# A change to a kernel

A Trainium2 kernel in raw Bass. Each change is traced through the code before it is run; then its result is given, and at the end why.

## The inputs

The reference program's inputs, by name, type and shape:

~~~text
L0_attn_a_x: float32 [16, 256, 128]
L0_attn_a_w_qkv: float32 [384, 128]
L0_attn_a_b_qkv: float32 [384]
L0_attn_a_w_out: float32 [128, 128]
L0_attn_a_b_out: float32 [128]
L0_attn_a_omega: float32 [2, 16, 8, 32]
L0_attn_a_quad_nodes: float32 [2]
L0_attn_a_quad_weights: float32 [2]
L0_attn_b_ln_g: float32 [128]
L0_attn_b_ln_b: float32 [128]
L0_attn_b_in_proj_w: float32 [512, 128]
L0_attn_b_conv_w: float32 [256, 1, 4]
L0_attn_b_conv_b: float32 [256]
L0_attn_b_x_proj_w: float32 [40, 256]
L0_attn_b_dt_proj_w: float32 [256, 8]
L0_attn_b_dt_proj_b: float32 [256]
L0_attn_b_A_log: float32 [256, 16]
L0_attn_b_D: float32 [256]
L0_attn_b_out_proj_w: float32 [128, 256]
L0_attn_b_glu_w: float32 [256, 128]
L0_attn_b_glu_b: float32 [256]
L0_ffn_w_gate: float32 [352, 128]
L0_ffn_w_up: float32 [352, 128]
L0_ffn_w_down: float32 [128, 352]
~~~

## The kernel

This version passes the check below. Parts that the changes do not touch are left out, as marked.

~~~python
from contextlib import ExitStack
import concourse.bass as bass
from concourse import mybir
ALU = mybir.AluOpType
ACT = mybir.ActivationFunctionType
AXIS = mybir.AxisListType
F32 = mybir.dt.float32
BF16 = mybir.dt.bfloat16
U32 = mybir.dt.uint32
P = 128
C = 128
BATCH, SEQ = 16, 256
SEQS = 2
TILES = SEQS * SEQ // P
TOK = SEQS * SEQ
GROUPS = BATCH // SEQS
HEADS, HD = 16, 8
NODES, FEAT = 2, 32
PAIRS = HEADS // 2
PH = NODES * FEAT
CHUNKS = SEQ // P
HID = 352
FP4_BLOCK = 16
HCH = [(0, 128), (128, 128), (256, 96)]
INNER, STATES, TAPS, RANK = 256, 16, 4, 8
DT = INNER // P
SLOTS = SEQS * PAIRS
PARTS = 3
BC = 2 * STATES
LN_EPS = 1e-5
EXP_LOW, EXP_HIGH = 2.0611536224385579e-09, 4.8516519540979028e+08
EXPONENT = 0x7F800000
ROUND = 1.5 * 2.0 ** 22
assert SLOTS == STATES
class Group:
    def __init__(self, register, offset):
        self.register, self.offset = register, offset
    def times(self, factor, plus):
        constant = self.offset * factor + plus
        return constant if self.register is None else self.register * factor + constant
class Events:
    def __init__(self, sem, per_group, unit):
        self.sem, self.per_group, self.unit = sem, per_group, unit
    def at(self, group, n):
        return group.times(self.per_group * self.unit, (2 * self.per_group + n) * self.unit)
def build(nc, x_in, w_qkv_t, b_qkv, w_out_t, b_out, omega_t, nodes, weights, ln_g, ln_b, in_w,
# ... lines 47 to 49 left out
    def sb(name, shape, dtype=F32):
        return ctx.enter_context(nc.sbuf_tensor(name, shape, dtype))
    def sem(name):
        return ctx.enter_context(nc.semaphore(name))
    every_event = []
    def events(name, per_group, unit=1):
        e = Events(sem(name), per_group, unit)
        every_event.append(e)
        return e
    with ctx:
        bank = ctx.enter_context(nc.psum_tensor("bank", [P, 8, 512], F32))
# ... lines 61 to 63 left out
        spread = sb("spread", [PARTS * BC, BC, P], BF16)
        minus_half = sb("minus_half", [P, P])
        plus_half = sb("plus_half", [P, 1])
        wqkv = sb("wqkv", [P, 3 * C])
# ... lines 68 to 89 left out
        bglu = sb("bglu", [P, 2])
        wscale = sb("wscale", [P, (6 * P + HID) // FP4_BLOCK, 2])
        magic = sb("magic", [P, 2 * HID])
        wgate = sb("wgate", [P, HID])
        wup = sb("wup", [P, HID])
        wdown = sb("wdown", [P, 3, C])
        xa = sb("xa", [P, TILES, C])
        xab = sb("xab", [P, TILES, C])
# ... lines 98 to 100 left out
        qk_sq = sb("qk_sq", [P, TILES, 2 * C])
        rnorm = sb("rnorm", [P, TILES * 2 * HEADS])
        vext = sb("vext", [P, TILES, HEADS, HD + 1])
        znt = sb("znt", [P, SEQS, 2, SEQ])
# ... lines 105 to 138 left out
        x4 = sb("x4", [P, TILES, C])
        wnat = state[:].rearrange("p s k t -> p (s k t)")[:, 0:6 * P + HID]
        wround = read[:].rearrange("p s k t -> p (s k t)")[:, 0:6 * P + HID]
        taps = s_diag
        loaded = sem("weights_loaded")
# ... lines 144 to 152 left out
            def __init__(self, name):
                self.stats = sb(name + "_stats", [P, TILES, 6])
                self.mean_var = sb(name + "_mv", [P, TILES, 2])
                self.rstd = sb(name + "_rstd", [P, TILES])
                self.counted = events(name + "_counted", 1)
                self.var = events(name + "_var", 1)
                self.eps = events(name + "_eps", 1)
                self.dev = events(name + "_rstd_ready", 1)
                self.normed = events(name + "_normed", TILES)
        class Quant:
            def __init__(self, name, n):
                self.n, self.blocks = n, n // FP4_BLOCK
                self.scale = sb(name + "_scale", [P, self.blocks])
                self.inv = sb(name + "_inv", [P, self.blocks])
                self.rounded = sb(name + "_rounded", [P, n])
                self.magic = magic[:, 0:n]
        class Ffn:
            def __init__(self, name):
                self.norm = Norm(name + "_ln")
                self.xq = sb(name + "_xq", [P, TILES * C])
                self.xqt = sb(name + "_xqt", [P, TOK])
                self.quant_x = Quant(name + "_qx", TILES * C)
                self.tanh = sb(name + "_tanh", [P, 2, HID])
                self.h = sb(name + "_h", [P, 2, HID])
                self.hq = sb(name + "_hq", [P, 2, HID])
                self.ht = sb(name + "_ht", [P, 2, 3, P])
                self.quant_h = Quant(name + "_qh", 2 * HID)
                self.steps = events(name + "_vector_steps", 7 + 2 * 8)
                self.x_rounded = events(name + "_x_rounded", 1)
                self.xq_done = events(name + "_xq", 1)
                self.xt_ps = events(name + "_xt_in_psum", 1)
                self.xt = events(name + "_xt", 1)
                self.gu_ps = events(name + "_gate_up_in_psum", 2)
                self.tanh_done = events(name + "_tanh", 2)
                self.gu_used = events(name + "_gate_up_used", 2)
                self.h_rounded = events(name + "_h_rounded", 2)
                self.hq_done = events(name + "_hq", 2)
                self.ht_ps = events(name + "_ht_in_psum", 2)
                self.ht_done = events(name + "_ht", 2)
                self.down_ps = events(name + "_down_in_psum", 1)
                self.result = events(name + "_result", 1)
        norm_a = Norm("a_ln")
        norm_o = Norm("b_outer_ln")
        norm_i = Norm("b_inner_ln")
        ffn_a = Ffn("a_ffn")
        ffn_b = Ffn("b_ffn")
        x_loaded = events("x_loaded", 1, 16)
        stored = events("stored", 1, 16)
        residual = events("a_residual_plus_bias", 1)
        xnt_ps = events("a_xnt_in_psum", 1)
        xnt = events("a_xnt", 1)
        qkv_ps = events("a_qkv_in_psum", TILES)
        qk_done = events("a_qk_biased", TILES)
        v_done = events("a_v_biased", TILES)
        squared = events("a_squared", TILES)
        sumsq = events("a_sum_of_squares", 1)
        sumsq_max = events("a_sum_guarded", 1)
        rnorm_done = events("a_rnorm", 1)
        zn_done = events("a_zn", SEQS)
        znt_ps = events("a_znt_in_psum", SEQS)
        znt_done = events("a_znt", SEQS)
        proj_ps = events("a_proj_in_psum", SLOTS)
        exp_done = events("a_exp", SLOTS)
        sq_done = events("a_proj_squared", SLOTS)
        clipped = events("a_exp_clipped", SLOTS)
        feat_done = events("a_features", SLOTS)
        s_ps = events("a_scores_in_psum", SLOTS)
        s_diag_done = events("a_scores_masked", SLOTS)
        s_cross_done = events("a_scores_cross", SLOTS)
        ctx_ps = events("a_context_in_psum", SLOTS)
        den_steps = events("a_denominator_steps", 2 * SEQS)
        att_done = events("a_attention", SEQS)
        att_t_ps = events("a_attention_t_in_psum", 1)
        att_t_done = events("a_attention_t", 1)
        proj_out_ps = events("a_out_proj_in_psum", 1)
        x1_done = events("a_x1", 1)
        x2_done = ffn_a.result
        xskip_done = events("b_x_plus_skip", 1)
        xnt_b_ps = events("b_xnt_in_psum", 1)
        xnt_b_done = events("b_xnt", 1)
        conv_ps = events("b_conv_in_psum", DT)
        half_x_done = events("b_half_x", DT)
        tanh_x_done = events("b_tanh_x", DT)
        u_done = events("b_u", DT)
        z_ps = events("b_z_in_psum", DT)
        tanh_z_done = events("b_tanh_z", DT)
        silu_z_done = events("b_silu_z", DT)
        xdbl_ps = events("b_x_dbl_in_psum", 1)
        rank_done = events("b_rank_rows", 1)
        hi_done = events("b_bc_high", 1)
        rest1_done = events("b_bc_rest", 1)
        mid_done = events("b_bc_middle", 1)
        mid2_done = events("b_bc_middle_below", 1)
        rest2_done = events("b_bc_rest_of_rest", 1)
        parts_done = events("b_bc_parts", 1)
        dt_ps = events("b_dt_in_psum", DT)
        dt_abs_done = events("b_dt_abs", DT)
        dt_pos_done = events("b_dt_positive", DT)
        dt_exp_done = events("b_dt_exp", 1)
        dt_log_done = events("b_dt_log", 1)
        dt_done = events("b_dt", 1)
        dtu_done = events("b_dtu", 1)
        bc_ps = events("b_bc_spread_in_psum", STATES)
        decay_done = events("b_decay", STATES)
        c_row_done = events("b_c_row", STATES)
# ... lines 258 to 273 left out
        def tiles_of(dram, group):
            start = group.times(TILES, 0)
            rows = dram[start:start + TILES] if group.register is None else dram[bass.ds(start, TILES)]
            return rows.rearrange("j p c -> p j c")
        def turns(engine, body):
            body(Group(None, 0), Group(None, -1), True, False)
            with engine.Fori(1, GROUPS) as i:
                body(Group(i, 0), Group(i, -1), True, True)
            body(Group(None, GROUPS), Group(None, GROUPS - 1), False, True)
        carried = sem("waits_carried")
        def carry_wait(engine):
            engine.sem_inc(carried, 1)
        block = ctx.enter_context(nc.Block())
        @block.sync
        def _(sp):
            def load(dst, src):
                sp.dma_start(dst, src).then_inc(loaded, 16)
                loaded_n[0] += 16
            for e in every_event:
                sp.sem_inc(e.sem, 2 * e.per_group * e.unit)
            load(wnat[:, 0:2 * P].rearrange("p (k c) -> p k c", k=2),
                 w_gate[0:2 * P].rearrange("(k p) c -> p k c", p=P))
            load(wnat[0:HID - 2 * P, 2 * P:3 * P], w_gate[2 * P:HID])
            load(wnat[:, 3 * P:5 * P].rearrange("p (k c) -> p k c", k=2),
                 w_up[0:2 * P].rearrange("(k p) c -> p k c", p=P))
            load(wnat[0:HID - 2 * P, 5 * P:6 * P], w_up[2 * P:HID])
            load(wnat[:, 6 * P:], w_down)
            load(wqkv[:], w_qkv_t)
# ... lines 302 to 329 left out
            def body(ga, gb, with_a, with_b):
                if with_a:
                    sp.wait_ge(norm_a.normed.sem, norm_a.normed.at(ga, 0))
                    carry_wait(sp)
                    sp.wait_ge(residual.sem, residual.at(ga, 0))
                    carry_wait(sp)
                    sp.dma_start(xa[:], tiles_of(x_tiles, ga)).then_inc(x_loaded.sem, 16)
                if with_b:
                    sp.wait_ge(ffn_b.result.sem, ffn_b.result.at(gb, 1))
                    carry_wait(sp)
                    sp.dma_start(tiles_of(out_tiles, gb), x4[:]).then_inc(stored.sem, 16)
            turns(sp, body)
            sp.wait_ge(stored.sem, stored.at(Group(None, GROUPS), 0))
        @block.gpsimd
        def _(pool):
            n = 0
            for tile, value in ((ident, 0.0), (causal, 1.0), (stack_id, 0.0), (minus_half, -0.5),
                                (plus_half, 0.5)):
                pool.memset(tile[:], value).then_inc(built, 1)
# ... lines 349 to 366 left out
                             ).then_inc(built, 1)
            n += 1
            pool.wait_ge(loaded, loaded_n[0])
            pool.tensor_scalar(root2s[:], node[:], 0.0, 2.0, ALU.max, ALU.mult).then_inc(built, 1)
            pool.tensor_scalar(minus_s[:], node[:], -1.0, 0.0, ALU.mult, ALU.add).then_inc(built, 1)
            pool.tensor_scalar(scale_f[:], scale_f[:], 0.0, 1.0, ALU.max, ALU.mult).then_inc(
                built, 1)
            n += 3
            pool.wait_ge(built, n)
            pool.tensor_tensor(root2s[:], root2s[:], plus_half[:], ALU.pow).then_inc(built, 1)
            pool.tensor_tensor(scale_f[:], scale_f[:], plus_half[:], ALU.pow).then_inc(built, 1)
            n += 2
            pool.wait_ge(built, n)
            pool.tensor_scalar(scale_f[:], scale_f[:], 1.0 / FEAT, 0.0, ALU.mult, ALU.add
                               ).then_inc(built, 1)
            n += 1
            assert n == BUILT
            pool.wait_ge(built, n)
            def deviation(norm, group):
                pool.wait_ge(norm.var.sem, norm.var.at(group, 1))
                carry_wait(pool)
                pool.tensor_scalar(norm.rstd[:], norm.mean_var[:, :, 1], LN_EPS, 1.0,
                                               ALU.add, ALU.mult).then_inc(norm.eps.sem, 1)
                pool.wait_ge(norm.eps.sem, norm.eps.at(group, 1))
                pool.tensor_tensor(norm.rstd[:], norm.rstd[:], minus_half[:, 0:TILES],
                                               ALU.pow).then_inc(norm.dev.sem, 1)
            def scale_hidden(f, group, pair):
                q = f.quant_h
                pool.wait_ge(f.h_rounded.sem, f.h_rounded.at(group, pair + 1))
                pool.wait_ge(f.ht_ps.sem, f.ht_ps.at(group, pair))
                pool.tensor_tensor(
                    blocks(f.hq[:].rearrange("p t n -> p (t n)")),
                    blocks(q.rounded[:]), across(q.scale[:], q.blocks), ALU.mult).then_inc(
                        f.hq_done.sem, 1)
            def body(ga, gb, with_a, with_b):
                if with_a:
                    deviation(norm_a, ga)
                    pool.wait_ge(x_loaded.sem, x_loaded.at(ga, 1))
                    pool.tensor_tensor(
                        xab[:], xa[:], bout[:].unsqueeze(1).broadcast_to([P, TILES, C]), ALU.add).then_inc(
                            residual.sem, 1)
                if with_b:
                    deviation(norm_o, gb)
                    pool.wait_ge(norm_o.normed.sem, norm_o.normed.at(gb, TILES))
                    pool.tensor_tensor(xskip[:], x2[:], skip[:], ALU.add).then_inc(
                        xskip_done.sem, 1)
                    deviation(norm_i, gb)
                if with_a:
                    pool.wait_ge(sumsq.sem, sumsq.at(ga, 1))
                    carry_wait(pool)
                    pool.tensor_scalar(rnorm[:], rnorm[:], 1e-24, 1.0, ALU.max,
                                                    ALU.mult).then_inc(sumsq_max.sem, 1)
                    pool.wait_ge(sumsq_max.sem, sumsq_max.at(ga, 1))
                    pool.tensor_tensor(rnorm[:], rnorm[:], minus_half[:], ALU.pow).then_inc(
                        rnorm_done.sem, 1)
                if with_b:
                    pool.wait_ge(dt_log_done.sem, dt_log_done.at(gb, 1))
                    pool.wait_ge(dt_pos_done.sem, dt_pos_done.at(gb, DT))
                    pool.tensor_tensor(dt[:], dt_abs[:], dt_pos[:], ALU.add).then_inc(
                        dt_done.sem, 1)
                    pool.wait_ge(dt_done.sem, dt_done.at(gb, 1))
                    pool.wait_ge(u_done.sem, u_done.at(gb, DT))
                    pool.tensor_tensor(dtu[:], dt[:], u[:], ALU.mult).then_inc(dtu_done.sem, 1)
                    for s in range(STATES):
                        pool.wait_ge(state_done.sem, state_done.at(gb, s + 1))
                        pool.wait_ge(c_row_done.sem, c_row_done.at(gb, s + 1))
                        pool.wait_ge(y_ps.sem, y_ps.at(gb, s - 1))
                        pool.tensor_tensor(
                            read[:, s % 2], state[:, s % 2],
                            c_row[:, s % 2].unsqueeze(1).broadcast_to([P, DT, TOK]), ALU.mult).then_inc(
                                read_done.sem, 1)
                    pool.wait_ge(y_skip_done.sem, y_skip_done.at(gb, DT))
                    pool.wait_ge(silu_z_done.sem, silu_z_done.at(gb, DT))
                    pool.tensor_tensor(y[:], y[:], silu_z[:], ALU.mult).then_inc(y_done.sem, 1)
                if with_a:
                    deviation(ffn_a.norm, ga)
                if with_b:
                    deviation(ffn_b.norm, gb)
                for pair in range(2):
                    if with_a:
                        scale_hidden(ffn_a, ga, pair)
                    if with_b:
                        scale_hidden(ffn_b, gb, pair)
            turns(pool, body)
        @block.scalar
        def _(act):
            act.wait_ge(loaded, loaded_n[0])
            act.activation(neg_a[:], neg_a[:], ACT.Exp).then_inc(exp_a, 1)
            act.wait_ge(turned, 1)
            act.activation(wgate[:], bank[:, 0, 0:HID], ACT.Copy).then_inc(copied, 1)
            act.activation(wup[:], bank[:, 1, 0:HID], ACT.Copy).then_inc(copied, 1)
            act.activation(wdown[:, 0:2], bank[:, 2, 0:2 * P].rearrange("p (k c) -> p k c", c=P),
                           ACT.Copy, scale=0.5).then_inc(copied, 1)
            act.activation(wdown[0:96, 2], bank[0:96, 2, 2 * P:3 * P], ACT.Copy, scale=0.5
                           ).then_inc(copied, 1)
            for k in range(DT):
                act.activation(taps_t[:, k], bank[:, 3 + k].rearrange("p (t c) -> p t c", c=P),
                               ACT.Copy).then_inc(copied, 1)
            def features_in(ga, s):
                act.wait_ge(proj_ps.sem, proj_ps.at(ga, s + 1))
                act.wait_ge(feat_done.sem, feat_done.at(ga, s - 1))
                act.activation(expf[:, s % 2], bank[:, 0], ACT.Exp,
                                           bias=minus_s[:], scale=root2s[:]).then_inc(
                                               exp_done.sem, 1)
                act.activation(sqf[:, s % 2], bank[:, 0], ACT.Square).then_inc(sq_done.sem, 1)
            def decay_in(gb, s):
                if s == 0:
                    act.wait_ge(dt_done.sem, dt_done.at(gb, 1))
                act.wait_ge(state_done.sem, state_done.at(gb, s - 1))
                for k in range(DT):
                    last = act.activation(
                        decay[:, s % 2, k, :, 1:],
                        dt[:, k].rearrange("p (b t) -> p b t", b=SEQS)[:, :, 1:], ACT.Exp,
                        scale=neg_a[:, k, s:s + 1])
                last.then_inc(decay_done.sem, 1)
            def c_out(gb, s):
                act.wait_ge(bc_ps.sem, bc_ps.at(gb, s + 1))
                act.wait_ge(read_done.sem, read_done.at(gb, s - 1))
                act.activation(c_row[:, s % 2], bank[:, 5], ACT.Copy).then_inc(c_row_done.sem, 1)
            def cross(ga, s):
                act.wait_ge(s_diag_done.sem, s_diag_done.at(ga, s + 1))
                act.wait_ge(ctx_ps.sem, ctx_ps.at(ga, s - 1))
                act.activation(
                    s_cross[:, s % 2], bank[:, 1:3, CHUNKS * P:(CHUNKS + 1) * P], ACT.Copy).then_inc(
                        s_cross_done.sem, 1)
            def ffn_tanh(f, group, pair):
                act.wait_ge(f.gu_ps.sem, f.gu_ps.at(group, pair + 1))
                act.wait_ge(f.gu_used.sem, f.gu_used.at(group, pair))
                act.activation(f.tanh[:], bank[:, 0:2, 0:HID], ACT.Tanh, scale=0.5).then_inc(
                    f.tanh_done.sem, 1)
            def ffn_ht(f, group, pair):
                act.wait_ge(f.ht_ps.sem, f.ht_ps.at(group, pair + 1))
                act.activation(f.ht[:, :, 0:2],
                               bank[:, 4:6, 0:2 * P].rearrange("p b (k t) -> p b k t", t=P), ACT.Copy)
                act.activation(f.ht[0:96, :, 2], bank[0:96, 4:6, 2 * P:3 * P], ACT.Copy).then_inc(
                    f.ht_done.sem, 1)
            def body(ga, gb, with_a, with_b):
                if with_a:
                    act.wait_ge(xnt_ps.sem, xnt_ps.at(ga, 1))
                    act.activation(xnt_a[:], bank[:, 0], ACT.Copy).then_inc(xnt.sem, 1)
                if with_b:
                    act.wait_ge(xnt_b_ps.sem, xnt_b_ps.at(gb, 1))
                    act.activation(
                        xnt_b[:, :, TAPS - 1:], bank[:, 5].rearrange("p (b t) -> p b t", b=SEQS),
                        ACT.Identity, scale=lng[:], bias=lnb[:]).then_inc(xnt_b_done.sem, 1)
                if with_a:
                    for t in range(TILES):
                        act.wait_ge(qk_done.sem, qk_done.at(ga, t + 1))
                        act.activation(qk_sq[:, t], qk[:, t], ACT.Square).then_inc(squared.sem, 1)
                if with_b:
                    for k in range(DT):
                        act.wait_ge(conv_ps.sem, conv_ps.at(gb, k + 1))
                        act.activation(half_x[:, k], bank[:, 6 + k], ACT.Identity,
                                                      scale=0.5, bias=convb[:, k:k + 1]).then_inc(
                                                          half_x_done.sem, 1)
                        act.activation(tanh_x[:, k], bank[:, 6 + k], ACT.Tanh,
                                                      scale=0.5, bias=convb[:, k:k + 1]).then_inc(
                                                          tanh_x_done.sem, 1)
                    for k in range(DT):
                        act.wait_ge(z_ps.sem, z_ps.at(gb, k + 1))
                        act.activation(tanh_z[:, k], bank[:, 5 + k], ACT.Tanh,
                                                      scale=0.5).then_inc(tanh_z_done.sem, 1)
                if with_a:
                    for b in range(SEQS):
                        act.wait_ge(znt_ps.sem, znt_ps.at(ga, b + 1))
                        act.activation(
                            znt[:, b], bank[:, b].rearrange("p (k t) -> p k t", k=2), ACT.Copy).then_inc(
                                znt_done.sem, 1)
                    features_in(ga, 0)
                if with_b:
                    act.wait_ge(xdbl_ps.sem, xdbl_ps.at(gb, 1))
                    act.activation(rank[96:96 + RANK], bank[96:96 + RANK, 7],
                                                ACT.Copy).then_inc(rank_done.sem, 1)
                    act.activation(bc_parts[:], bank[0:96, 7], ACT.Copy).then_inc(hi_done.sem, 1)
                    act.wait_ge(rest1_done.sem, rest1_done.at(gb, 1))
                    act.activation(bc_parts[32:64], bc_rest[32:64], ACT.Copy).then_inc(
                        mid_done.sem, 1)
                    act.activation(bc_parts[64:96], bc_rest[64:96], ACT.Copy).then_inc(
                        mid2_done.sem, 1)
                    act.wait_ge(rest2_done.sem, rest2_done.at(gb, 1))
                    act.activation(bc_parts[64:96], bc_rest[64:96], ACT.Copy).then_inc(
                        parts_done.sem, 1)
                    for k in range(DT):
                        act.wait_ge(dt_ps.sem, dt_ps.at(gb, k + 1))
                        act.activation(dt_abs[:, k], bank[:, 5 + k], ACT.Abs,
                                                      bias=bdt[:, k:k + 1]).then_inc(
                                                          dt_abs_done.sem, 1)
                    act.wait_ge(dt_abs_done.sem, dt_abs_done.at(gb, DT))
                    act.activation(dt_abs[:], dt_abs[:], ACT.Exp, scale=-1.0).then_inc(
                        dt_exp_done.sem, 1)
                    act.wait_ge(dt_exp_done.sem, dt_exp_done.at(gb, 1))
                    act.activation(dt_abs[:], dt_abs[:], ACT.Ln, bias=1.0).then_inc(
                        dt_log_done.sem, 1)
                    decay_in(gb, 0)
                    c_out(gb, 0)
                for s in range(SLOTS):
                    if s + 1 < SLOTS:
# ... lines 564 to 573 left out
                if with_b:
                    act.wait_ge(mix_ps.sem, mix_ps.at(gb, 1))
                    act.activation(mix_t[:], bank[:, 4], ACT.Gelu).then_inc(gelu_done.sem, 1)
                    act.wait_ge(glu_ps.sem, glu_ps.at(gb, 1))
                    act.activation(gate_t[:], bank[:, 6], ACT.Tanh, scale=0.5,
                                                     bias=bglu[:, 1:2]).then_inc(
                                                         gate_tanh_done.sem, 1)
# ... lines 581 to 602 left out
        def _(dve):
            n = 0
            def step(instruction):
                nonlocal n
                n += 1
                instruction.then_inc(derived, 1)
                dve.wait_ge(derived, n)
# ... lines 610 to 614 left out
            wq = wnat
            nb = (6 * P + HID) // FP4_BLOCK
            scale, inv = wscale[:, :, 0], wscale[:, :, 1]
            step(dve.tensor_reduce(scale, blocks(wq), AXIS.X, ALU.max, apply_absolute_value=True))
            step(dve.tensor_scalar(scale, scale, 1.0 / 6.0, 1e-12, ALU.mult, ALU.max))
            step(dve.reciprocal(inv, scale))
            step(dve.tensor_tensor(blocks(wq), blocks(wq), across(inv, nb), ALU.mult))
            step(dve.tensor_scalar(wround.bitcast(U32), wq.bitcast(U32), EXPONENT, None,
                                   ALU.bitwise_and))
            step(dve.tensor_scalar(wround, wround, 1.0, ROUND, ALU.max, ALU.mult))
            step(dve.tensor_tensor(wq, wq, wround, ALU.add))
            step(dve.tensor_tensor(wq, wq, wround, ALU.subtract))
            step(dve.tensor_tensor(blocks(wq), blocks(wq), across(scale, nb), ALU.mult))
            for k in range(DT):
                for t in range(TAPS):
                    step(dve.tensor_scalar(taps[:, k, t], win[:, k], convw[:, k, t:t + 1], None,
                                           ALU.mult))
            assert n == DERIVED
            dve.tensor_scalar(convb[:], convb[:], 0.5, None, ALU.mult).then_inc(scaled, 1)
            dve.tensor_scalar(wmix[:], wmix[:], 0.5, None, ALU.mult).then_inc(scaled, 1)
            dve.tensor_scalar(bglu[:, 1:2], bglu[:, 1:2], 0.5, None, ALU.mult).then_inc(scaled, 1)
            dve.wait_ge(exp_a, 1)
            dve.tensor_scalar(neg_a[:], neg_a[:], -1.0, None, ALU.mult).then_inc(scaled, 1)
            dve.wait_ge(built, BUILT)
            def statistics(norm, group, src):
                for t in range(TILES):
                    last = dve.bn_stats(norm.stats[:, t], src[:, t])
                last.then_inc(norm.counted.sem, 1)
                dve.wait_ge(norm.counted.sem, norm.counted.at(group, 1))
                carry_wait(dve)
                for t in range(TILES):
                    last = dve.bn_aggr(norm.mean_var[:, t], norm.stats[:, t])
                last.then_inc(norm.var.sem, 1)
            def normalise(norm, group, src, dst):
                dve.wait_ge(norm.dev.sem, norm.dev.at(group, 1))
                for t in range(TILES):
                    dve.tensor_scalar(
                        dst[:, t], src[:, t], norm.mean_var[:, t, 0:1], norm.rstd[:, t:t + 1],
                        ALU.subtract, ALU.mult).then_inc(norm.normed.sem, 1)
            def round_fp4(f, group, q, values, guard, n):
                step = f.steps
                dve.tensor_reduce(q.scale[:], blocks(values), AXIS.X, ALU.max,
                                  apply_absolute_value=True).then_inc(step.sem, 1)
                dve.wait_ge(step.sem, step.at(group, n + 1))
                dve.tensor_scalar(q.scale[:], q.scale[:], 1.0 / 6.0, guard, ALU.mult, ALU.max
                                  ).then_inc(step.sem, 1)
                dve.wait_ge(step.sem, step.at(group, n + 2))
                dve.reciprocal(q.inv[:], q.scale[:]).then_inc(step.sem, 1)
                dve.wait_ge(step.sem, step.at(group, n + 3))
                dve.tensor_tensor(blocks(values), blocks(values), across(q.inv[:], q.blocks),
                                  ALU.mult).then_inc(step.sem, 1)
                dve.wait_ge(step.sem, step.at(group, n + 4))
                dve.tensor_scalar(q.magic.bitcast(U32), values.bitcast(U32), EXPONENT, None,
                                  ALU.bitwise_and).then_inc(step.sem, 1)
                dve.wait_ge(step.sem, step.at(group, n + 5))
                dve.tensor_scalar(q.magic, q.magic, 1.0, ROUND, ALU.max, ALU.mult
                                  ).then_inc(step.sem, 1)
                dve.wait_ge(step.sem, step.at(group, n + 6))
# ... lines 673 to 675 left out
            def ffn_input(f, group):
                norm = f.norm
                dve.wait_ge(norm.normed.sem, norm.normed.at(group, TILES))
                q = f.quant_x
                round_fp4(f, group, q, f.xq[:], 1e-12, 0).then_inc(f.x_rounded.sem, 1)
                dve.wait_ge(f.x_rounded.sem, f.x_rounded.at(group, 1))
                dve.tensor_tensor(blocks(f.xq[:]), blocks(q.rounded[:]),
                                                across(q.scale[:], q.blocks), ALU.mult).then_inc(
                                                    f.xq_done.sem, 1)
            def hidden(f, group, pair):
                dve.wait_ge(f.tanh_done.sem, f.tanh_done.at(group, pair + 1))
                dve.scalar_tensor_tensor(f.h[:], f.tanh[:], 1.0, bank[:, 0:2, 0:HID], ALU.add,
                                         ALU.mult).then_inc(f.steps.sem, 1)
                dve.wait_ge(f.steps.sem, f.steps.at(group, 7 + 8 * pair + 1))
                dve.tensor_tensor(f.h[:], f.h[:], bank[:, 2:4, 0:HID], ALU.mult).then_inc(
                    f.gu_used.sem, 1)
                dve.wait_ge(f.gu_used.sem, f.gu_used.at(group, pair + 1))
                dve.wait_ge(f.hq_done.sem, f.hq_done.at(group, pair))
                round_fp4(f, group, f.quant_h,
                                         f.h[:].rearrange("p t n -> p (t n)"), 2e-12, 8 + 8 * pair).then_inc(
                                             f.h_rounded.sem, 1)
            def ffn_result(f, group, x_src, dst, n_bank):
                dve.wait_ge(f.down_ps.sem, f.down_ps.at(group, 1))
                dve.tensor_tensor(
                    dst[:], bank[:, n_bank].rearrange("p (t c) -> p t c", c=C), x_src[:], ALU.add).then_inc(
                        f.result.sem, 1)
            def features(ga, s):
                dve.wait_ge(exp_done.sem, exp_done.at(ga, s + 1))
                dve.tensor_scalar(expf[:, s % 2], expf[:, s % 2], EXP_LOW, EXP_HIGH,
                                             ALU.max, ALU.min).then_inc(clipped.sem, 1)
                dve.wait_ge(clipped.sem, clipped.at(ga, s + 1))
                dve.wait_ge(sq_done.sem, sq_done.at(ga, s + 1))
                dve.wait_ge(s_ps.sem, s_ps.at(ga, s - 1))
                dve.scalar_tensor_tensor(feat[:, s % 2], expf[:, s % 2], scale_f[:],
                                                      sqf[:, s % 2], ALU.mult, ALU.mult).then_inc(
                                                          feat_done.sem, 1)
            def drive(gb, s):
                dve.wait_ge(bc_ps.sem, bc_ps.at(gb, s + 1))
                dve.wait_ge(read_done.sem, read_done.at(gb, s - 1))
                dve.tensor_tensor(
                    state[:, s % 2], dtu[:], bank[:, 4].unsqueeze(1).broadcast_to([P, DT, TOK]),
                    ALU.mult).then_inc(drive_done.sem, 1)
            def scan(gb, s):
                dve.wait_ge(decay_done.sem, decay_done.at(gb, s + 1))
                dve.wait_ge(drive_done.sem, drive_done.at(gb, s + 1))
                dve.tensor_tensor_scan(
                    state[:, s % 2].rearrange("p k t -> p (k t)"),
                    decay[:, s % 2].rearrange("p k b t -> p (k b t)"),
                    state[:, s % 2].rearrange("p k t -> p (k t)"), 0.0, ALU.mult, ALU.add).then_inc(
                        state_done.sem, 1)
            def mask(ga, s):
                dve.wait_ge(s_ps.sem, s_ps.at(ga, s + 1))
                dve.wait_ge(ctx_ps.sem, ctx_ps.at(ga, s - 1))
                dve.tensor_tensor(
                    s_diag[:, s % 2].rearrange("p (h k) t -> p h k t", h=2),
                    bank[:, 1:3, 0:CHUNKS * P].rearrange("p h (k t) -> p h k t", t=P),
                    causal[:].unsqueeze(1).unsqueeze(1).broadcast_to([P, 2, CHUNKS, P]), ALU.mult).then_inc(
                        s_diag_done.sem, 1)
            def attention_out(ga, b):
                dve.wait_ge(ctx_ps.sem, ctx_ps.at(ga, PAIRS * (b + 1)))
                o = bank[:, 3, 0:CHUNKS * HEADS * (HD + 1)].rearrange("p (h e) -> p h e", e=HD + 1)
                dve.tensor_scalar(rden[:], o[:, :, HD], 1e-6, None, ALU.max
                                  ).then_inc(den_steps.sem, 1)
                dve.wait_ge(den_steps.sem, den_steps.at(ga, 2 * b + 1))
                dve.reciprocal(rden[:], rden[:]).then_inc(den_steps.sem, 1)
                dve.wait_ge(den_steps.sem, den_steps.at(ga, 2 * b + 2))
                dve.tensor_tensor(
                    att[:, CHUNKS * b:CHUNKS * (b + 1)].rearrange("p k (h d) -> p (k h) d", d=HD),
                    o[:, :, 0:HD], rden[:].unsqueeze(2).broadcast_to([P, CHUNKS * HEADS, HD]),
                    ALU.mult).then_inc(att_done.sem, 1)
            def body(ga, gb, with_a, with_b):
                if with_a:
                    dve.wait_ge(x_loaded.sem, x_loaded.at(ga, 1))
                    statistics(norm_a, ga, xa)
                if with_b:
                    dve.wait_ge(x2_done.sem, x2_done.at(gb, 1))
                    statistics(norm_o, gb, x2)
                if with_a:
                    normalise(norm_a, ga, xa, xn_a)
                if with_b:
                    normalise(norm_o, gb, x2, skip)
                    dve.wait_ge(norm_o.normed.sem, norm_o.normed.at(gb, TILES))
                    statistics(norm_i, gb, skip)
                    normalise(norm_i, gb, skip, xn_b)
                if with_a:
                    for t in range(TILES):
                        dve.wait_ge(qkv_ps.sem, qkv_ps.at(ga, t + 1))
                        dve.tensor_tensor(qk[:, t], bank[:, 1 + t, 0:2 * C],
                                                     bqkv[:, 0:2 * C], ALU.add).then_inc(
                                                         qk_done.sem, 1)
                        dve.tensor_tensor(
                            vext[:, t, :, 0:HD],
                            bank[:, 1 + t, 2 * C:3 * C].rearrange("p (h d) -> p h d", d=HD),
                            bqkv[:, 2 * C:].rearrange("p (h d) -> p h d", d=HD), ALU.add).then_inc(
                                v_done.sem, 1)
                    dve.wait_ge(squared.sem, squared.at(ga, TILES))
                    dve.tensor_reduce(
                        rnorm[:], qk_sq[:].rearrange("p t (h d) -> p (t h) d", d=HD), AXIS.X,
                        ALU.add).then_inc(sumsq.sem, 1)
                if with_b:
                    for k in range(DT):
                        dve.wait_ge(half_x_done.sem, half_x_done.at(gb, k + 1))
                        dve.wait_ge(tanh_x_done.sem, tanh_x_done.at(gb, k + 1))
                        dve.scalar_tensor_tensor(u[:, k], tanh_x[:, k], 1.0,
                                                           half_x[:, k], ALU.add, ALU.mult).then_inc(
                                                               u_done.sem, 1)
                if with_a:
                    dve.wait_ge(rnorm_done.sem, rnorm_done.at(ga, 1))
                    dve.wait_ge(qk_done.sem, qk_done.at(ga, TILES))
                    for b in range(SEQS):
                        rows = slice(CHUNKS * b, CHUNKS * (b + 1))
                        cols = slice(CHUNKS * 2 * HEADS * b, CHUNKS * 2 * HEADS * (b + 1))
                        v = qk[:, rows].rearrange("p t (h d) -> p (t h) d", d=HD)
                        dve.tensor_tensor(
                            v, v, rnorm[:, cols].unsqueeze(2).broadcast_to(
                                [P, CHUNKS * 2 * HEADS, HD]), ALU.mult).then_inc(zn_done.sem, 1)
                if with_b:
                    for k in range(DT):
                        dve.wait_ge(tanh_z_done.sem, tanh_z_done.at(gb, k + 1))
                        dve.scalar_tensor_tensor(
                            silu_z[:, k], tanh_z[:, k], 1.0, bank[:, 5 + k], ALU.add, ALU.mult).then_inc(
                                silu_z_done.sem, 1)
                    dve.wait_ge(hi_done.sem, hi_done.at(gb, 1))
                    dve.tensor_tensor(bc_rest[:], bank[0:96, 7], bc_parts[:],
                                                    ALU.subtract).then_inc(rest1_done.sem, 1)
                    dve.wait_ge(mid2_done.sem, mid2_done.at(gb, 1))
                    dve.wait_ge(rest1_done.sem, rest1_done.at(gb, 1))
                    dve.tensor_tensor(bc_rest[64:96], bc_rest[64:96],
                                                    bc_parts[64:96], ALU.subtract).then_inc(
                                                        rest2_done.sem, 1)
                    for k in range(DT):
                        dve.wait_ge(dt_abs_done.sem, dt_abs_done.at(gb, k + 1))
                        dve.tensor_scalar(dt_pos[:, k], bank[:, 5 + k],
                                                         bdt[:, k:k + 1], 0.0, ALU.add, ALU.max).then_inc(
                                                             dt_pos_done.sem, 1)
                if with_a:
                    features(ga, 0)
                if with_b:
                    dve.wait_ge(dtu_done.sem, dtu_done.at(gb, 1))
                    drive(gb, 0)
                    scan(gb, 0)
                for s in range(SLOTS):
                    if s + 1 < SLOTS:
                        if with_a:
                            features(ga, s + 1)
                        if with_b:
                            drive(gb, s + 1)
                    if with_a:
                        mask(ga, s)
                        if s % PAIRS == 0 and s > 0:
                            attention_out(ga, s // PAIRS - 1)
                    if with_b and s + 1 < SLOTS:
                        scan(gb, s + 1)
                if with_a:
                    attention_out(ga, SEQS - 1)
                if with_b:
                    dve.wait_ge(y_ps.sem, y_ps.at(gb, STATES))
                    for k in range(DT):
                        dve.scalar_tensor_tensor(
                            y[:, k], u[:, k], dskip[:, k:k + 1], bank[:, 6 + k], ALU.mult,
                            ALU.add).then_inc(y_skip_done.sem, 1)
                if with_a:
                    dve.wait_ge(proj_out_ps.sem, proj_out_ps.at(ga, 1))
                    dve.tensor_tensor(
                        x1[:], bank[:, 1].rearrange("p (t c) -> p t c", c=C), xab[:], ALU.add).then_inc(
                            x1_done.sem, 1)
                    dve.wait_ge(x1_done.sem, x1_done.at(ga, 1))
                    statistics(ffn_a.norm, ga, x1)
                    normalise(ffn_a.norm, ga, x1,
                              ffn_a.xq[:].rearrange("p (t c) -> p t c", c=C))
                if with_b:
                    dve.wait_ge(gate_tanh_done.sem, gate_tanh_done.at(gb, 1))
                    dve.tensor_scalar(gate_t[:], gate_t[:], 0.5, 0.5, ALU.mult,
                                                   ALU.add).then_inc(gate_done.sem, 1)
                    dve.wait_ge(gate_done.sem, gate_done.at(gb, 1))
                    dve.scalar_tensor_tensor(glu_t[:], bank[:, 5], bglu[:, 0:1],
                                                         gate_t[:], ALU.add, ALU.mult).then_inc(
                                                             glu_done.sem, 1)
                if with_a:
                    ffn_input(ffn_a, ga)
                if with_b:
                    dve.wait_ge(glu_tok_ps.sem, glu_tok_ps.at(gb, 1))
                    dve.tensor_tensor(
                        x3[:], bank[:, 7].rearrange("p (t c) -> p t c", c=C), xskip[:], ALU.add).then_inc(
                            x3_done.sem, 1)
                    dve.wait_ge(x3_done.sem, x3_done.at(gb, 1))
                    statistics(ffn_b.norm, gb, x3)
                    normalise(ffn_b.norm, gb, x3,
                              ffn_b.xq[:].rearrange("p (t c) -> p t c", c=C))
                    ffn_input(ffn_b, gb)
                for pair in range(2):
                    if with_a:
                        hidden(ffn_a, ga, pair)
                    if with_b:
                        hidden(ffn_b, gb, pair)
                if with_a:
                    dve.wait_ge(xskip_done.sem, xskip_done.at(ga, -1))
                    ffn_result(ffn_a, ga, x1, x2, 6)
                if with_b:
                    dve.wait_ge(stored.sem, stored.at(gb, 0))
                    ffn_result(ffn_b, gb, x3, x4, 7)
            turns(dve, body)
        @block.tensor
        def _(pe):
            pe.wait_ge(built, BUILT)
            pe.wait_ge(derived, DERIVED)
            for w in range(2):
                for k, (c0, size) in enumerate(HCH):
                    pe.transpose(bank[:, w, c0:c0 + size],
                                 wnat[0:size, (3 * w + k) * P:(3 * w + k + 1) * P],
                                 ident[0:size, 0:size])
# ... lines 887 to 895 left out
            def transpose_tiles(dst, src):
                for t in range(TILES):
                    last = pe.transpose(dst[:, t * P:(t + 1) * P], src[:, t], ident[:])
                return last
            def project(ga, s):
                b, j = divmod(s, PAIRS)
                pe.wait_ge(znt_done.sem, znt_done.at(ga, b + 1))
                if s == 0:
                    pe.wait_ge(znt_done.sem, znt_done.at(ga, SEQS))
                else:
                    pe.wait_ge(sq_done.sem, sq_done.at(ga, s))
                rows = slice(32 * (j // 2), 32 * (j // 2 + 1))
                pe.matmul(bank[:, 0], omega[rows, j % 2], znt[rows, b], start=True,
                                     stop=True).then_inc(proj_ps.sem, 1)
# ... lines 910 to 941 left out
            def spread_bc(gb, s):
                pe.wait_ge(drive_done.sem, drive_done.at(gb, s))
                pe.wait_ge(c_row_done.sem, c_row_done.at(gb, s))
                pe.matmul(bank[:, 4], spread[:, s], bc_parts[:], start=True, stop=True)
                pe.matmul(bank[:, 5], spread[:, STATES + s], bc_parts[:], start=True,
                                   stop=True).then_inc(bc_ps.sem, 1)
            def sum_states(gb, s):
                pe.wait_ge(read_done.sem, read_done.at(gb, s + 1))
                for k in range(DT):
                    last = pe.matmul(bank[:, 6 + k], ident[:], read[:, s % 2, k],
                                     start=(s == 0), stop=(s == STATES - 1))
                last.then_inc(y_ps.sem, 1)
            def gate_up(f, group, pair):
                for t in range(2):
                    tile = f.xqt[:, (2 * pair + t) * P:(2 * pair + t + 1) * P]
                    pe.matmul(bank[:, t, 0:HID], tile, wgate[:], start=True, stop=True)
                    last = pe.matmul(bank[:, 2 + t, 0:HID], tile, wup[:], start=True, stop=True)
                last.then_inc(f.gu_ps.sem, 1)
            def hidden_t(f, group, pair):
                pe.wait_ge(f.hq_done.sem, f.hq_done.at(group, pair + 1))
                for t in range(2):
                    for k, (c0, size) in enumerate(HCH):
                        last = pe.transpose(bank[0:size, 4 + t, k * P:(k + 1) * P],
                                            f.hq[:, t, c0:c0 + size], ident[:])
                last.then_inc(f.ht_ps.sem, 1)
            def down(f, group, pair, n_bank):
                pe.wait_ge(f.ht_done.sem, f.ht_done.at(group, pair + 1))
                for t in range(2):
                    tile = 2 * pair + t
                    for k, (c0, size) in enumerate(HCH):
                        last = pe.matmul(bank[:, n_bank, tile * C:(tile + 1) * C],
                                         f.ht[0:size, t, k], wdown[0:size, k],
                                         start=(k == 0), stop=(k == 2))
                if pair == 1:
                    last.then_inc(f.down_ps.sem, 1)
# ... lines 977 to 1124 left out
def blocks(values):
    return values.rearrange("p (b e) -> p b e", e=FP4_BLOCK)
def across(scales, n):
    return scales.unsqueeze(2).broadcast_to([P, n, FP4_BLOCK])
BUILT = 8 + 2 + 3 + 1 + 3 + 2 + 1
DERIVED = 9 + DT * TAPS
def kernel(**inputs):
# ... lines 1132 to 1136 left out
    A, B, F = "L0_attn_a_", "L0_attn_b_", "L0_ffn_"
    def columns(v):
        return v.reshape(-1, P).T
# ... lines 1140 to 1167 left out
    for name, value in layout.items():
        value = np.ascontiguousarray(value)
        arrays[name + "_dram"] = value
        args.append(nc.dram_tensor(name + "_dram", value.shape, mybir.dt.from_np(value.dtype),
                                   kind="ExternalInput").ap())
    args.append(nc.dram_tensor("out_dram", (BATCH, SEQ, C), F32, kind="ExternalOutput").ap())
# ... lines 1174 to 1176 left out
~~~

## The check

Each version is built for the chip and then run in the instruction-level simulator with its race detector on. The run must end, and the outputs must be finite and agree with the reference within bounds. A version can fail by a data race, a semaphore race, a deadlock, NaN or inf, wrong values, a read of memory that it has not written, or a refusal by the build. The simulator fills memory that was never written with NaN and refuses most reads of bytes that still belong to an earlier tile. The race detector takes semaphore waits and drains, with what follows from them, as order. Queue order serves between TensorE's matmuls and transposes, except in the row-tile case below; on another engine it does not order a compute instruction's write after an earlier compute instruction's read, whatever the distance. It also counts as data races, when nothing orders them, two engines on one PSUM bank and 32-partition quadrant, reads included; two matmuls from different row tiles of one tiling mode into one bank and quadrant; and two Pool instructions in which different Q7 cores both read or both write the same 16 partitions, the cores being counted from each operand's start partition. A wait on an engine's compute instruction covers its earlier compute instructions. Most reads of SBUF or PSUM bytes last written under another tensor's name are refused, padding included.

## Change 1, to the kernel above

~~~diff
--- before.py
+++ after.py
@@ -207,6 +207,7 @@
         squared = events("a_squared", TILES)
         sumsq = events("a_sum_of_squares", 1)
         sumsq_max = events("a_sum_guarded", 1)
+        norm_log = events("a_log_of_sum", 1)
         rnorm_done = events("a_rnorm", 1)
         zn_done = events("a_zn", SEQS)
         znt_ps = events("a_znt_in_psum", SEQS)
@@ -412,13 +413,7 @@
                         xskip_done.sem, 1)
                     deviation(norm_i, gb)
                 if with_a:
-                    pool.wait_ge(sumsq.sem, sumsq.at(ga, 1))
-                    carry_wait(pool)
-                    pool.tensor_scalar(rnorm[:], rnorm[:], 1e-24, 1.0, ALU.max,
-                                                    ALU.mult).then_inc(sumsq_max.sem, 1)
-                    pool.wait_ge(sumsq_max.sem, sumsq_max.at(ga, 1))
-                    pool.tensor_tensor(rnorm[:], rnorm[:], minus_half[:], ALU.pow).then_inc(
-                        rnorm_done.sem, 1)
+                    pass
                 if with_b:
                     pool.wait_ge(dt_log_done.sem, dt_log_done.at(gb, 1))
                     pool.wait_ge(dt_pos_done.sem, dt_pos_done.at(gb, DT))
@@ -492,7 +487,7 @@
             def ffn_tanh(f, group, pair):
                 act.wait_ge(f.gu_ps.sem, f.gu_ps.at(group, pair + 1))
                 act.wait_ge(f.gu_used.sem, f.gu_used.at(group, pair))
-                act.activation(f.tanh[:], bank[:, 0:2, 0:HID], ACT.Tanh, scale=0.5).then_inc(
+                act.activation(f.tanh[:], bank[:, 0:2, 0:HID], ACT.Silu).then_inc(
                     f.tanh_done.sem, 1)
             def ffn_ht(f, group, pair):
                 act.wait_ge(f.ht_ps.sem, f.ht_ps.at(group, pair + 1))
@@ -513,6 +508,12 @@
                     for t in range(TILES):
                         act.wait_ge(qk_done.sem, qk_done.at(ga, t + 1))
                         act.activation(qk_sq[:, t], qk[:, t], ACT.Square).then_inc(squared.sem, 1)
+                if with_a:
+                    act.wait_ge(sumsq_max.sem, sumsq_max.at(ga, 1))
+                    act.activation(rnorm[:], rnorm[:], ACT.Ln).then_inc(norm_log.sem, 1)
+                    act.wait_ge(norm_log.sem, norm_log.at(ga, 1))
+                    act.activation(rnorm[:], rnorm[:], ACT.Exp, scale=-0.5).then_inc(
+                        rnorm_done.sem, 1)
                 if with_b:
                     for k in range(DT):
                         act.wait_ge(conv_ps.sem, conv_ps.at(gb, k + 1))
@@ -772,6 +773,9 @@
                     dve.tensor_reduce(
                         rnorm[:], qk_sq[:].rearrange("p t (h d) -> p (t h) d", d=HD), AXIS.X,
                         ALU.add).then_inc(sumsq.sem, 1)
+                    dve.wait_ge(sumsq.sem, sumsq.at(ga, 1))
+                    dve.tensor_scalar(rnorm[:], rnorm[:], 1e-24, None, ALU.max).then_inc(
+                        sumsq_max.sem, 1)
                 if with_b:
                     for k in range(DT):
                         dve.wait_ge(half_x_done.sem, half_x_done.at(gb, k + 1))
~~~

### Trace

1. The diff, hunk by hunk.
 - Hunk 1 adds `norm_log = events("a_log_of_sum", 1)`, one semaphore with one event per group.
 - Hunk 2 removes from Pool the waits on `sumsq` and `sumsq_max`, one `carry_wait`, the guard of `rnorm` (inc `sumsq_max`) and the `pow` (inc `rnorm_done`).
 - Hunk 3 changes `ffn_tanh`: it writes `ACT.Silu` of banks 0 and 1 to `f.tanh`, where it wrote `ACT.Tanh` with `scale=0.5`.
 - Hunk 4 adds on ScalarE, after the four `Square` trips, a wait on `sumsq_max`, an in-place `Ln` of `rnorm` (inc `norm_log`), a wait on it, and an in-place `Exp` with `scale=-0.5` (inc `rnorm_done`).
 - Hunk 5 adds on VectorE a wait on `sumsq` and an in-place `max` with 1e-24 (inc `sumsq_max`).

2. Semaphore counts. `Events.at(group, n)` with `per_group = 1` gives group + 2 + n. SP adds 2 at the start through `for e in every_event`, and `norm_log` is in that list. For group 0 the value is 2, the wait is for 3, and the one `Ln` makes 3. In the loop at i = 7 the wait is for 10, reached by the eighth `Ln`. The last trip with `with_a` is i = 7, and the closing body has `with_a` False, so nothing waits there. `sumsq`, `sumsq_max` and `rnorm_done` still get exactly one increment per group. SP issues its initial increments ahead of its loads, and ScalarE starts with `act.wait_ge(loaded, loaded_n[0])`, so those increments come before the new waits.

3. Does the data chain on `rnorm` hold? `tensor_reduce` writes it and increments `sumsq`. VectorE waits for `sumsq.at(ga, 1)` before the guard, which matters because the Trainium skill's VectorE page says the DRAIN does not make a same-engine read-after-write safe. The guard increments `sumsq_max`, ScalarE waits for it, `Ln` increments `norm_log`, ScalarE waits for that, and `Exp` increments `rnorm_done`. VectorE's consumer has `dve.wait_ge(rnorm_done.sem, rnorm_done.at(ga, 1))`. Each read has its wait.

4. Can the next group's reduce overwrite `rnorm` while the scaling multiply of the previous group still reads it? Those multiplies increment `zn_done`. The `znt` copies feed `project`, whose `proj_ps` feeds `features_in`. VectorE later waits for `exp_done` in `features`. The printed part of PE does not show its wait on `zn_done`. There is also a printed chain that does not need it: the reduce of group g+1 follows `squared.at(ga, TILES)`, ScalarE reads `qk` only after `qk_done`, and the VectorE instruction that increments `qk_done` is later in the queue than the multiply. A wait on an engine's compute instruction covers its earlier compute instructions, so the multiply is covered and the question closes on `dve.wait_ge(squared.sem, squared.at(ga, TILES))`.

5. Could different increments meet one wait? The `sumsq_max` increment of g+1 comes after `squared` of g+1, which ScalarE issues after its own wait for `sumsq_max` of g. The `rnorm_done` increment of g+1 needs `sumsq_max` of g+1, which VectorE issues after its wait for `rnorm_done` of g. After SP's initial increment, `norm_log` is incremented and waited on by ScalarE alone, and its next increment is issued after its wait. The VectorE wait on `sumsq` is likewise followed by the next increment only a group later. These close.

6. What did Pool's removed wait carry? After the removal, Pool meets `dt_log_done` and `dt_pos_done` in the b half before writing `dt`. Those cover ScalarE's earlier reads in `decay_in` and VectorE's earlier reads of `dtu` in `drive`. The a half of Pool next runs `deviation(ffn_a.norm, ga)`, which waits for `norm.var`, an increment VectorE issues after the previous `normalise`. `xab` is written after `norm_a.var` of the same group, later in VectorE's queue than the previous `x1` add. No printed Pool write rests on `sumsq`. The removed `carry_wait` increments `carried`; no printed wait reads `carried`, and the left-out lines could hold one.

7. Is there a cycle? ScalarE now blocks between the `Square` loop and the conv reads until VectorE's guard. VectorE reaches the guard after `qkv_ps`, its biases and `squared`, which, apart from the last `v` bias, ScalarE already needed or has already supplied. VectorE's wait for `half_x_done` comes after the guard. ScalarE already waited for the last `qk_done` there, so the new wait adds only the last `v` bias, the reduce and the guard. No cycle appears.

8. Legality and range of the new operands. `rnorm` is fp32 SBUF [128, 128]. VectorE `max` with an immediate and ScalarE `Ln`/`Exp` are ordinary forms there. The Trainium skill's ScalarE page names `Exp`, `Ln` and `Silu` among the functions. The guard keeps the input of `Ln` at 1e-24 or above: the log is at least about -55.3, and the exponential at most about 1e12, as with `pow`. `exp(-0.5 ln x)` is x to the power -0.5, so this part of the result is kept.

9. Now the FFN change. Its only reader is `hidden`: `dve.scalar_tensor_tensor(f.h[:], f.tanh[:], 1.0, bank[:, 0:2, 0:HID], ALU.add, ALU.mult)`. It computes (f.tanh + 1) · g, and the next line multiplies by the up value in banks 2 and 3. Before, (tanh(g/2) + 1) · g equals 2 · silu(g), and `wdown` is copied with `scale=0.5`, which removes the 2. The diff leaves both of these lines unchanged.

10. The numbers after the change. `f.tanh` holds silu(g), so `h` is (silu(g) + 1) · g · up. At g = 1 the factor is 1.731 against 1.462. At g = 2 it is 2.762 · 2 = 5.52 against 3.52. At g = -2 it is (1 - 0.238) · -2 = -1.52 against -0.477. At g = 0.2 it is 0.222 against 0.220, so small gates would hide much of the error. The size of g depends on the gate weights, which are inputs not shown, while the tokens are normalised to unit variance over 128 channels. Does `round_fp4` rescue it? It scales each block by its own maximum and `f.quant_h.scale` multiplies back, so the wrong magnitude stays. Both `ffn_a` and `ffn_b` use this path, in all pairs and groups.

11. Are order and finiteness affected by hunk 3? The destination, the banks, the waits on `gu_ps` and `gu_used` and the increment of `tanh_done` are the same. Silu is finite for finite g, so no NaN arises.

12. Weighing. The rebuilt `rnorm` chain holds in counts, order and value. Hunk 3 puts silu(g) where tanh(g/2) is expected, on every schedule and in both FFNs. The forecast is finite but wrong values. The remaining doubt is whether the gates are small enough for the bounds.

Verdict before the run: it gives wrong values (chance of passing: 7 in 100).

### Result

The version failed with a data race.

~~~text
RaceCondition: Single-core race (core 0)
READ(xab) without proper synchronization with prior op WRITE(xab) which is Pool instruction #28, but this READ is only synchronized with Pool instructions through #27.
Prior Instruction I-313 :  PL TensorTensor wait:S[x_loaded]>=48 out=[dt.float32@xab_set:[[512, 128], [1, 512]]] in=[dt.float32@xa_set:[[512, 128], [1, 512]], dt.float32@bout_set:[[128, 128], [0, 4], [1, 128]]] op=AluOpType.add  update:S[a_residual_plus_bias]++1
Current Instruction I-1534 : DVE TensorTensor wait:S[a_out_proj_in_psum]>=3 out=[dt.float32@x1_set:[[512, 128], [1, 512]]] in=[dt.float32@bank_set+512:[[4096, 128], [1, 512]], dt.float32@xab_set:[[512, 128], [1, 512]]] op=AluOpType.add  update:S[a_x1]++1
~~~

## Trying a fix

VectorE's `x1` add for group 0 (`a_out_proj_in_psum` >= 3) reads `xab`. Pool instruction #28 wrote it, but VectorE is synchronized with Pool only through #27, matching the `pow` of `deviation(norm_a, ga)` immediately ahead of the `xab` add. No VectorE wait names `residual`. Formerly Pool's later `pow` on `rnorm` incremented `rnorm_done`, and VectorE's wait on that covered `xab`. Hunks 2 and 4 moved this increment to ScalarE, which never waits for #28. The `x1` add needs a direct wait on `residual`. Pool's move can then stay.

Step 9 found a second fault: `hidden` still applies the tanh formula to Silu. It needs 2 · silu(g) · up, since `wdown` carries 0.5 and the guard is 2e-12. Doubling in the first instruction keeps every `steps` count.

~~~diff
--- before.py
+++ after.py
@@ -686,6 +686,5 @@
             def hidden(f, group, pair):
                 dve.wait_ge(f.tanh_done.sem, f.tanh_done.at(group, pair + 1))
-                dve.scalar_tensor_tensor(f.h[:], f.tanh[:], 1.0, bank[:, 0:2, 0:HID], ALU.add,
-                                         ALU.mult).then_inc(f.steps.sem, 1)
+                dve.tensor_scalar(f.h[:], f.tanh[:], 2.0, None, ALU.mult).then_inc(f.steps.sem, 1)
                 dve.wait_ge(f.steps.sem, f.steps.at(group, 7 + 8 * pair + 1))
                 dve.tensor_tensor(f.h[:], f.h[:], bank[:, 2:4, 0:HID], ALU.mult).then_inc(
@@ -840,4 +839,5 @@
                             ALU.add).then_inc(y_skip_done.sem, 1)
                 if with_a:
+                    dve.wait_ge(residual.sem, residual.at(ga, 1))
                     dve.wait_ge(proj_out_ps.sem, proj_out_ps.at(ga, 1))
                     dve.tensor_tensor(
~~~

The new wait covers Pool's `xab` write. The next `residual` increment follows Pool's wait for the next `norm_a.var`, which VectorE issues after the new wait, so no semaphore race arises. Pool adds `xab` ahead of its b half, so no cycle appears. Doubling Silu restores the value that `wdown` expects, with counts unchanged. Remaining risks are the simulator's Silu near FP4 rounding boundaries, and an order in left-out lines that rested on Pool's old `sumsq` wait. Chance of passing: 86 in 100.

The patched version passed the check.

The run confirms that the two hunks together satisfy the check; neither was tested alone, and nothing ran on a chip. The wait cures the race and keeps `Ln`, `Exp` and Silu, though bodies with `with_b` True already have `dtu_done` behind the `xab` write. "ScalarE, which never waits for #28" is false: in the first body its `ht_ps` wait follows Pool's `hq_done`, but only after its `rnorm_done` increment.

## Why change 1 failed

By the check's rule, a wait on an engine's compute instruction covers its earlier compute instructions. A `rnorm_done` increment from Pool therefore covered the earlier `xab` write too. One from ScalarE covers ScalarE's earlier instructions and what they waited for, and none of those waits follows the `xab` write in the first body. In later bodies the `dtu_done` wait would cover `xab`, but in the first body `with_b` is False.

The second fault's rule is algebra: (tanh(g/2) + 1) · g is 2 · silu(g), so a reader given silu(g) may apply only the 2.

The Trainium skill's architecture page says engines run in parallel and synchronise only through semaphores, so a chip has the same unordered read. The attention work in between makes a stale value improbable, but nothing excludes it.

The trace in hindsight. Step 6 stopped short. It asked what Pool's removed `sumsq` wait had protected and concluded "No printed Pool write rests on `sumsq`". That statement holds for the printed code, but it covers only later Pool writes. The trace did not ask which readers on other engines relied on Pool's removed increment of `rnorm_done`. Step 3 noticed the new producer but followed only `rnorm`.

Step 12's statement that the `rnorm` chain holds is right for `rnorm` alone. Its forecast named wrong values and left only the size of the gates as a doubt, so it missed the race.

The Silu arithmetic of steps 9 and 10 recounts correctly. Its effect on the outputs was not run, since the race is what was reported. The patched version keeps `ACT.Silu` and changes the reader in `hidden` instead.

To carry over. When a computation moves to another engine and its semaphore's producer moves with it, list every earlier write and read of the old producer, and everything it had waited for, that the semaphore's waiters relied on, and see that another wait covers each. Do this in the first body too, where the waits of the b half are absent.
